# A change to a kernel

A Trainium2 kernel in raw Bass. Each change is traced through the code before it is run; then its result is given, and at the end why.

## The kernel

This version passes the check below. Parts that the changes do not touch are left out, as marked.

~~~python
import concourse.bass as bass
from concourse import mybir
from contextlib import ExitStack
FP32 = mybir.dt.float32
BF16 = mybir.dt.bfloat16
ALU = mybir.AluOpType
ACT = mybir.ActivationFunctionType
AX = mybir.AxisListType
B, S, D, H, FF = 16, 128, 256, 16, 1024
DH = D // H
P = 128
C = D // P
G = 4
NG = B // G
T = G * S
FC = FF // P
HC = H // C
HALF = HC // 2
U = G * C
MAGIC = 12582912.0
STEPS = [
    [("ctx", {}), ("stage", {}), ("tin", {}), ("local", {}), ("out", {"w": "Wo"}),
     ("norm", {"eps": 1e-5}), ("post", {"g": "L0_ln1_g", "b": "L0_ln1_b"}), ("tin", {"g": "L0_ln1_g", "b": "L0_ln1_b"}),
     ("bias", {"v": "L0_b2"}), ("ffn", {"w1": "W1", "b1": "L0_b1", "w2": "W2", "act": "relu"}),
     ("norm", {"eps": 1e-5}), ("post", {"g": "L0_ln2_g", "b": "L0_ln2_b"})],
    [("ctx", {}),
     ("norm", {"eps": 1e-5}), ("tin", {"g": "L1_ln1_g", "b": "L1_ln1_b"}), ("bias", {"v": "L1_a1_bo"}),
     ("att", {"w": "a1_w%s", "src": "self", "quant": 0}), ("out", {"w": "a1_wo"}),
     ("norm", {"eps": 1e-5}), ("tin", {"g": "L1_ln2_g", "b": "L1_ln2_b"}), ("bias", {"v": "L1_a2_bo"}),
     ("att", {"w": "a2_w%s", "src": "ctx", "quant": 1}), ("out", {"w": "a2_wo"}),
     ("norm", {"eps": 1e-5}), ("tin", {"g": "L1_ln3_g", "b": "L1_ln3_b"}), ("bias", {"v": "L1_ff_b2"}),
     ("ffn", {"w1": "ff_w1", "b1": "L1_ff_b1", "w2": "ff_w2", "act": "geglu"})],
    [("ctx", {}), ("stage", {}), ("tin", {}), ("bias", {"v": "L2_mha1_bo"}),
     ("att", {"w": "mha1_w%s", "src": "self", "b": "L2_mha1_b%s", "mask": "look"}), ("out", {"w": "mha1_wo"}),
     ("norm", {"eps": 1e-6}), ("post", {"g": "L2_ln1_g", "b": "L2_ln1_b"}), ("tin", {"g": "L2_ln1_g", "b": "L2_ln1_b"}),
     ("bias", {"v": "L2_mha2_bo"}),
     ("att", {"w": "mha2_w%s", "src": "ctx", "b": "L2_mha2_b%s", "mask": "pad"}), ("out", {"w": "mha2_wo"}),
     ("norm", {"eps": 1e-6}), ("post", {"g": "L2_ln2_g", "b": "L2_ln2_b"}), ("tin", {"g": "L2_ln2_g", "b": "L2_ln2_b"}),
     ("bias", {"v": "L2_ffn_b2"}), ("ffn", {"w1": "ffn_w1", "b1": "L2_ffn_b1", "w2": "ffn_w2", "act": "relu"}),
     ("norm", {"eps": 1e-6}), ("post", {"g": "L2_ln3_g", "b": "L2_ln3_b"})],
    [("ctx", {}),
     ("norm", {"eps": 1e-5}), ("tin", {"g": "L3_ln1_g", "b": "L3_ln1_b"}), ("bias", {"v": "L3_ca_ob"}),
     ("att", {"w": "ca_%sw", "src": "ctx", "b": "L3_ca_%sb"}), ("out", {"w": "ca_ow"}),
     ("norm", {"eps": 1e-5}), ("tin", {"g": "L3_ln2_g", "b": "L3_ln2_b"}), ("bias", {"v": "L3_sa_ob"}),
     ("att", {"w": "sa_%sw", "src": "self", "b": "L3_sa_%sb", "mask": "drop"}), ("out", {"w": "sa_ow"}),
     ("norm", {"eps": 1e-5}), ("tin", {"g": "L3_ln3_g", "b": "L3_ln3_b"}), ("bias", {"v": "L3_b2"}),
     ("ffn", {"w1": "w1", "b1": "L3_b1", "w2": "w2", "act": "gelu"})],
]
NL = len(STEPS)
def events_of(kind, arg):
    ev = [kind]
    if kind in ("stage", "norm"):
        ev.append("xn")
    if kind in ("out", "ffn"):
        ev.append("yadd")
    if kind == "att" and "quant" in arg:
        ev.append("qatt")
    if kind == "att" and "mask" in arg:
        ev.append("matt")
    if kind == "ffn" and arg["act"] == "geglu":
        ev.append("geglu")
    return ev
KINDS = ["ctx", "stage", "norm", "xn", "tin", "bias", "local", "att", "qatt", "matt", "out", "ffn", "geglu", "yadd", "post"]
PER_PASS = {k: [sum(k in events_of(*s) for s in layer) for layer in STEPS] for k in KINDS}
BEFORE = {k: [NG * sum(PER_PASS[k][:n]) for n in range(NL + 1)] for k in KINDS}
def layer_weights():
    def dd(names, pre):
        return [(n, pre + n, D, D) for n in names]
    return [
        dd(["Wq", "Wk", "Wv", "Wo"], "L0_xattn_") + [("W1", "L0_xattn_W1", D, FF), ("W2", "L0_xattn_W2", FF, D)],
        dd(["a1_wq", "a1_wk", "a1_wv", "a1_wo", "a2_wq", "a2_wk", "a2_wv", "a2_wo"], "L1_xattn_")
        + [("ff_w1", "L1_xattn_ff_w1", D, 2 * FF), ("ff_w2", "L1_xattn_ff_w2", FF, D)],
        dd(["mha1_wq", "mha1_wk", "mha1_wv", "mha1_wo", "mha2_wq", "mha2_wk", "mha2_wv", "mha2_wo"], "L2_xattn_")
        + [("ffn_w1", "L2_xattn_ffn_w1", D, FF), ("ffn_w2", "L2_xattn_ffn_w2", FF, D)],
        dd(["ca_qw", "ca_kw", "ca_vw", "ca_ow", "sa_qw", "sa_kw", "sa_vw", "sa_ow"], "L3_xattn_")
        + [("w1", "L3_xattn_w1", D, FF), ("w2", "L3_xattn_w2", FF, D)],
    ]
WEIGHTS = layer_weights()
COLUMNS = [("L0_ln1_g", D), ("L0_ln1_b", D), ("L0_b1", FF)] \
    + [(f"L1_ln{n}_{v}", D) for n in (1, 2, 3) for v in "gb"] + [("L1_ff_b1", 2 * FF)] \
    + [(f"L2_mha{n}_b{v}", D) for n in (1, 2) for v in "qk"] + [(f"L2_ln{n}_{v}", D) for n in (1, 2) for v in "gb"] \
    + [("L2_ffn_b1", FF)] \
    + [(f"L3_{n}_{v}b", D) for n in ("ca", "sa") for v in "qk"] + [(f"L3_ln{n}_{v}", D) for n in (1, 2, 3) for v in "gb"] \
    + [("L3_b1", FF)]
ROWS = ["L0_ln1_g", "L0_ln1_b", "L0_b2", "L0_ln2_g", "L0_ln2_b", "L1_a1_bo", "L1_a2_bo", "L1_ff_b2",
        "L2_mha1_bo", "L2_mha1_bv", "L2_ln1_g", "L2_ln1_b", "L2_mha2_bo", "L2_mha2_bv", "L2_ln2_g", "L2_ln2_b",
        "L2_ffn_b2", "L2_ln3_g", "L2_ln3_b", "L3_ca_ob", "L3_ca_vb", "L3_sa_ob", "L3_sa_vb", "L3_b2"]
DELTAS = ["d_q1", "d_k1", "d_v1", "d_w1", "d_q2", "d_k2", "d_v2", "d_w2"]
def program(nc, a, out):
    ctx = ExitStack()
    with ctx:
        def sb(name, shape, dt=FP32):
            return ctx.enter_context(nc.sbuf_tensor(name, shape, dt))
        def sem(name):
            return ctx.enter_context(nc.semaphore(name))
        w_slot = [sb("w_slot0", [P, C * 4 * 2 * D + 2 * C * FF]), sb("w_slot1", [P, C * 8 * D + C * 2 * FF + FC * D])]
        x_all = sb("x_all", [P, B, D])
        xn = sb("xn", [P, G, D])
        ctx_in = sb("ctx_in", [P, G, D])
        hT = sb("hT", [P, C, T])
        cT = sb("cT", [P, C, T])
        QT = sb("QT", [P, C, T])
        KT = sb("KT", [P, C, T])
        V = sb("V", [P, G, H, DH + 1])
        O = sb("O", [P, G, D])
        QTb = sb("QTb", [P, C, T], BF16)
        KTb = sb("KTb", [P, C, T], BF16)
        Vb = sb("Vb", [P, G, D], BF16)
        work = sb("work", [P, 8192])
        ident = sb("ident", [P, P])
        ident_b = sb("ident_b", [P, P], BF16)
        own_head = sb("own_head", [P, HC])
        own_head_b = sb("own_head_b", [P, HC], BF16)
        vrows = sb("vrows", [P, P])
        vcols = sb("vcols", [P, P])
        vcols_q = sb("vcols_q", [P, P])
        rows = sb("rows", [P, len(ROWS), D])
        look = sb("look", [P, S])
        pad = sb("pad", [P, B, S])
        drop_in = sb("drop_in", [P, S], mybir.dt.uint8)
        drop = sb("drop", [P, S])
        seen = sb("seen", [P, S])
        live = sb("live", [P, 3])
        keep_in = sb("keep_in", [P, B], mybir.dt.int32)
        keep = sb("keep", [P, B])
        deltas = sb("deltas", [P, 8])
        rdeltas = sb("rdeltas", [P, 8])
        score_scale = sb("score_scale", [P, 2])
        out_scale = sb("out_scale", [P, 2])
        neg_half = sb("neg_half", [P, G])
        stats = sb("stats", [P, G, 6])
        meanvar = sb("meanvar", [P, G, 2])
        vareps = sb("vareps", [P, G])
        rstd = sb("rstd", [P, G])
        rowmax = sb("rowmax", [P, 2, H])
        rowsum = sb("rowsum", [P, 2, H])
        rowinv = sb("rowinv", [P, 2, H])
        oinv = sb("oinv", [P, 2, H])
        E = sb("E", [P, 2, D])
        UN = HC * S
        prob = [work[:, UN * n:UN * (n + 1)] for n in range(4)]
        KB = [work[:, UN * (4 + n):UN * (5 + n)] for n in range(2)]
        PT = [work[:, UN * (6 + n):UN * (7 + n)] for n in range(2)]
        KBb = [k[:, 0:UN // 2].bitcast(BF16) for k in KB]
        PTb = [p[:, 0:UN // 2].bitcast(BF16) for p in PT]
        probb = [p[:, UN // 2:UN].bitcast(BF16) for p in PT]
        hid = work[:, 0:FC * T].rearrange("p (c t) -> p c t", c=FC)
        gate = [work[:, FC * T + n * T:FC * T + (n + 1) * T] for n in range(2)]
        prod = [work[:, 2048 * n:2048 * (n + 1)] for n in range(4)]
        OT = sb("OT", [P, C, T])
        ps = ctx.enter_context(nc.psum_tensor("ps", [P, 8, 512], FP32))
        def bank(n, width=512):
            return ps[:, n, 0:width]
        names = """live_step waits_passed x_loaded ctx_loaded vrows_loaded rows_loaded small_loaded stored
            ident_zeroed ident_ready own_zeroed own_half own_ready consts_ready vcols_ps vcols_ready tables_ready
            ctx_ps ctx_ready xn_ready tin_ps hT_ready stats_ready moments_ready eps_added rstd_ready
            scaled_in post_done bias_done yadd_done y_ps
            q_ps k_ps v_ps q_ready k_ready v_ready quant_a quant_b KB_ready scores_ps masked max_ready shifted exp_ready
            sum_ready inv_ready weighted rounded prob_ready PT_ps PT_ready o_ps oinv_ready o_ready ot_ps ot_ready
# ... lines 160 to 162 left out
        s = {n: sem(n) for n in names}
        w_att = [sem(f"w_att{n}") for n in range(NL)]
        w_ffn = [sem(f"w_ffn{n}") for n in range(NL)]
        def use(kind, layer, g, k):
            n = PER_PASS[kind][layer]
            return g * n + (BEFORE[kind][layer] + k)
        weight = []
        for layer in range(NL):
            at, table = 0, {}
            for name, arg, k, n in WEIGHTS[layer]:
# ... lines 173 to 181 left out
        def col(name, c, table=vcols):
            return table[:, col_at[name][0] + c:col_at[name][0] + c + 1]
        def row(name):
            return rows[:, ROWS.index(name), :]
        def src_of(name):
            return a[name[0:3] + "xattn_" + name[3:]]
        def numbered(layer):
            n = {k: 0 for k in KINDS}
            for kind, arg in STEPS[layer]:
                yield kind, arg, dict(n)
                for e in events_of(kind, arg):
                    n[e] += 1
        def x_of(g, j):
            return x_all[:, bass.ds(g * G + j, 1), :]
        def wait_apart(eng, signal, value):
            eng.wait_ge(signal, value)
            eng.sem_inc(s["waits_passed"], 1)
        N_SMALL = 4 + len(DELTAS)
        block = ctx.enter_context(nc.Block())
        @block.sync
        def _(sp):
# ... lines 203 to 205 left out
            def load_weights(layer):
                for name, arg, k, n in WEIGHTS[layer]:
                    done = w_att[layer] if n == D and k == D else w_ffn[layer]
                    sp.dma_start(weight[layer][name], a[arg].rearrange("(c p) n -> p c n", p=P)).then_inc(done, 16)
            def load_ctx_at(t, g):
                sp.wait_ge(s["ctx_ps"], t * C)
                sp.dma_start(ctx_in[:, :, :], ctx_view[:, bass.ds(g * G, G), :]).then_inc(s["ctx_loaded"], 16)
# ... lines 213 to 227 left out
            load_weights(1)
            with sp.Fori(1, NG) as g:
                load_ctx_at(g, g)
                sp.wait_ge(s["xn_ready"], G * (use("xn", 0, g, 0) - PER_PASS["xn"][0] + 1))
                sp.dma_start(x_all[:, bass.ds(g * G, G), :], x_view[:, bass.ds(g * G, G), :]).then_inc(s["x_loaded"], 16)
            load_ctx_at(NG, 0)
            for layer in range(1, NL):
                with sp.Fori(1, NG - 1) as g:
                    load_ctx_at(g + layer * NG, g)
                if layer + 1 < NL:
                    sp.wait_ge(s["yadd_done"], G * BEFORE["yadd"][layer])
                    load_weights(layer + 1)
                load_ctx_at(NG - 1 + layer * NG, NG - 1)
                if layer + 1 < NL:
                    load_ctx_at((layer + 1) * NG, 0)
            with sp.Fori(0, NG) as g:
                sp.wait_ge(s["yadd_done"], G * use("yadd", NL - 1, g, PER_PASS["yadd"][NL - 1]))
                sp.dma_start(out_view[:, bass.ds(g * G, G), :], x_all[:, bass.ds(g * G, G), :]).then_inc(s["stored"], 16)
            sp.wait_ge(s["stored"], 16 * NG)
        @block.tensor
        def _(pe):
            def product(dst, lhsT, rhs, chunks):
                for c in range(chunks):
                    mm = pe.matmul(dst, lhsT(c), rhs(c), start=(c == 0), stop=(c == chunks - 1))
                return mm
            def tok(j):
                return slice(j * S, (j + 1) * S)
            def ctx_step(layer, g):
                pe.wait_ge(s["ctx_loaded"], 16 * (use("ctx", layer, g, 0) + 1))
                for c in range(C):
                    for j in range(G):
                        mm = pe.transpose(bank(2 + c)[:, tok(j)], ctx_in[:, j, c * P:(c + 1) * P], ident[:, :])
                    mm.then_inc(s["ctx_ps"], 1)
            def tin_step(layer, g, n):
                pe.wait_ge(s["xn_ready"], G * use("xn", layer, g, n["xn"]))
                for c in range(C):
                    for j in range(G):
                        mm = pe.transpose(bank(c)[:, tok(j)], xn[:, j, c * P:(c + 1) * P], ident[:, :])
                    mm.then_inc(s["tin_ps"], 1)
            def local_step(layer, g, n):
                w = weight[layer]
                pe.wait_ge(s["hT_ready"], C * use("tin", layer, g, n["tin"]))
                pe.wait_ge(s["ctx_ready"], C * (use("ctx", layer, g, 0) + 1))
                for j in range(G):
                    product(bank(2 * j)[:, 0:D], lambda c: hT[:, c, tok(j)], lambda c: w["Wq"][:, c, :], C)
                    product(bank(2 * j)[:, D:2 * D], lambda c: cT[:, c, tok(j)], lambda c: w["Wk"][:, c, :], C)
                    product(bank(2 * j + 1)[:, 0:D], lambda c: cT[:, c, tok(j)], lambda c: w["Wv"][:, c, :], C)\
                        .then_inc(s["loc_ps"], 1)
# ... lines 276 to 293 left out
                def scores(u):
                    j, c = u // C, u % C
                    if u == 0:
                        pe.wait_ge(s["q_ready"], C * (att + 1))
                        pe.wait_ge(s["k_ready"], C * (att + 1))
                    pe.wait_ge(s["KB_ready"], U * att + u + 1)
                    if u >= C:
                        pe.wait_ge(s["shifted"], U * att + u - C + 1)
                    for half in range(2):
                        mm = pe.matmul(bank(2 * c + half), q_at[:, c, tok(j)],
                                       k_at[u % 2][:, half * 512:(half + 1) * 512], start=True, stop=True)
                    mm.then_inc(s["scores_ps"], 1)
# ... lines 306 to 312 left out
                    for half in range(2):
                        if u >= 1:
                            pe.wait_ge(s["PT_ready"], 2 * (U * att + u - 1) + half + 1)
                        for h in range(HALF):
                            cols = slice((half * HALF + h) * S, (half * HALF + h + 1) * S)
                            if quant:
                                mm = pe.transpose(bank(4 + half).bitcast(BF16)[:, h * S:(h + 1) * S], probb[u % 2][:, cols], eye[:, :])
                            else:
                                mm = pe.transpose(bank(4 + half)[:, h * S:(h + 1) * S], prob[u % 4][:, cols], eye[:, :])
                        mm.then_inc(s["PT_ps"], 1)
                def values(u):
                    j, c = u // C, u % C
                    pe.wait_ge(s["PT_ready"], 2 * (U * att + u + 1))
                    if j >= 2 and c == 0:
                        pe.wait_ge(s["o_ready"], G * (use("out", layer, g, n["out"])) + j - 1)
                    for h in range(HC):
                        hh = c * HC + h
                        rhs = Vb[:, j, hh * DH:(hh + 1) * DH] if quant else V[:, j, hh, :]
                        lhsT = (PTb if quant else PT)[u % 2][:, h * S:(h + 1) * S]
                        mm = pe.matmul(bank(6 + j % 2)[:, hh * width:(hh + 1) * width], lhsT, rhs, start=True, stop=True)
                    mm.then_inc(s["o_ps"], 1)
                lag = 3 if quant else 2
                for i in range(U + lag + 1):
                    if i < U:
                        scores(i)
                    if 0 <= i - lag < U:
                        turn(i - lag)
                    if 0 <= i - lag - 1 < U:
                        values(i - lag - 1)
            def out_step(layer, g, n, arg):
                k = use("out", layer, g, n["out"])
                y = use("yadd", layer, g, n["yadd"])
                pe.wait_ge(s["o_ready"], G * (k + 1))
                for j in range(G):
                    for c in range(C):
                        mm = pe.transpose(bank(j)[:, c * P:(c + 1) * P], O[:, j, c * P:(c + 1) * P], ident[:, :])
                    mm.then_inc(s["ot_ps"], 1)
                for j in range(G):
                    pe.wait_ge(s["ot_ready"], G * k + j + 1)
                    product(bank(4 + j)[:, 0:D], lambda c: OT[:, c, tok(j)], lambda c: weight[layer][arg["w"]][:, c, :], C)\
                        .then_inc(s["y_ps"], 1)
            def ffn_step(layer, g, n, arg):
                w1, w2 = weight[layer][arg["w1"]], weight[layer][arg["w2"]]
                k = use("ffn", layer, g, n["ffn"])
                pe.wait_ge(s["hT_ready"], C * use("tin", layer, g, n["tin"]))
                for f in range(FC):
                    if arg["act"] == "geglu":
                        if f >= 2:
                            pe.wait_ge(s["hid_ready"], FC * k + f - 1)
                        product(bank(2 * (f % 2) + 1), lambda c: w1[:, c, FF + f * P:FF + (f + 1) * P], lambda c: hT[:, c, :], C)\
                            .then_inc(s["gate_ps"], 1)
                        product(bank(2 * (f % 2)), lambda c: w1[:, c, f * P:(f + 1) * P], lambda c: hT[:, c, :], C)\
                            .then_inc(s["hid_ps"], 1)
                    else:
                        if f >= 4:
                            pe.wait_ge(s["hid_ready"], FC * k + f - 3)
                        product(bank(f % 4), lambda c: w1[:, c, f * P:(f + 1) * P], lambda c: hT[:, c, :], C)\
                            .then_inc(s["hid_ps"], 1)
                pe.wait_ge(s["hid_ready"], FC * (k + 1))
                for j in range(G):
                    product(bank(4 + j)[:, 0:D], lambda f: hid[:, f, tok(j)], lambda f: w2[:, f, :], FC).then_inc(s["y_ps"], 1)
            pe.wait_ge(s["ident_ready"], 2)
            pe.wait_ge(s["vrows_loaded"], 16 * len(COLUMNS))
            pe.transpose(bank(0)[:, 0:n_cols], vrows[0:n_cols, :], ident[0:n_cols, 0:n_cols]).then_inc(s["vcols_ps"], 1)
            pe.wait_ge(s["tables_ready"], 1)
            for layer in range(NL):
                n_att = sum(1 for w in WEIGHTS[layer] if w[2] == D and w[3] == D)
                pe.wait_ge(w_att[layer], 16 * n_att)
                pe.wait_ge(w_ffn[layer], 16 * (len(WEIGHTS[layer]) - n_att))
                with pe.Fori(0, NG) as g:
                    for kind, arg, n in numbered(layer):
                        if kind == "ctx":
                            ctx_step(layer, g)
                        elif kind == "tin":
                            tin_step(layer, g, n)
                        elif kind == "local":
                            local_step(layer, g, n)
                        elif kind == "att":
                            att_step(layer, g, n, arg)
                        elif kind == "out":
                            out_step(layer, g, n, arg)
                        elif kind == "ffn":
                            ffn_step(layer, g, n, arg)
        @block.scalar
        def _(act):
            def tok(j):
                return slice(j * S, (j + 1) * S)
            def ctx_step(layer, g):
                k = use("ctx", layer, g, 0)
                for c in range(C):
                    act.wait_ge(s["ctx_ps"], C * k + c + 1)
                    act.activation(cT[:, c, :], bank(2 + c), ACT.Copy).then_inc(s["ctx_ready"], 1)
            def stage_step(layer, g, n):
                act.wait_ge(s["x_loaded"], 16 * (g + 1) if layer == 0 else 16 * NG)
                act.wait_ge(s["yadd_done"], G * use("yadd", layer, g, 0))
                act.wait_ge(s["post_done"], G * use("post", layer, g, 0))
                act.activation(xn[:, :, :], x_all[:, bass.ds(g * G, G), :], ACT.Copy).then_inc(s["xn_ready"], G)
            def tin_step(layer, g, n, arg):
                k = use("tin", layer, g, n["tin"])
                for c in range(C):
                    act.wait_ge(s["tin_ps"], C * k + c + 1)
                    if arg:
                        act.activation(hT[:, c, :], bank(c), ACT.Identity, bias=col(arg["b"], c), scale=col(arg["g"], c))\
                            .then_inc(s["hT_ready"], 1)
                    else:
                        act.activation(hT[:, c, :], bank(c), ACT.Copy).then_inc(s["hT_ready"], 1)
            def local_step(layer, g, n):
                k = use("local", layer, g, 0)
                for j in range(G):
                    act.wait_ge(s["loc_ps"], G * k + j + 1)
                    act.activation(KT[:, j // 2, (j % 2) * D:(j % 2 + 1) * D], bank(2 * j)[:, D:2 * D], ACT.Copy,
                                   scale=keep[:, bass.ds(g * G + j, 1)]).then_inc(s["locK_ready"], 1)
                    act.activation(QT[:, j // 2, (j % 2) * D:(j % 2 + 1) * D], bank(2 * j)[:, 0:D], ACT.Copy)\
                        .then_inc(s["locQ_ready"], 1)
                    act.activation(V.rearrange("p g h d -> p (g h d)")[:, j * D:(j + 1) * D], bank(2 * j + 1)[:, 0:D], ACT.Copy)\
                        .then_inc(s["locV_ready"], 1)
                for j in range(G):
                    act.wait_ge(s["E_shift"], G * k + j + 1)
                    act.activation(E[:, j % 2, :], E[:, j % 2, :], ACT.Exp).then_inc(s["E_exp"], 1)
            def att_step(layer, g, n, arg):
                quant = "quant" in arg
                att = use("att", layer, g, n["att"])
                if not quant:
                    scale = float(DH) ** -0.5
                    for c in range(C):
                        act.wait_ge(s["q_ps"], C * att + c + 1)
                        act.activation(QT[:, c, :], bank(c), ACT.Identity, bias=col(arg["b"] % "q", c, vcols_q), scale=scale)\
                            .then_inc(s["q_ready"], 1)
                    for c in range(C):
                        act.wait_ge(s["k_ps"], C * att + c + 1)
                        act.activation(KT[:, c, :], bank(2 + c), ACT.Identity, bias=col(arg["b"] % "k", c))\
                            .then_inc(s["k_ready"], 1)
                def exps(u):
                    act.wait_ge(s["shifted"], U * att + u + 1)
                    scale = score_scale[:, arg["quant"]:arg["quant"] + 1] if quant else 1.0
                    act.activation(prob[u % 4], prob[u % 4], ACT.Exp, scale=scale).then_inc(s["exp_ready"], 1)
                def integers(u):
                    qatt = use("qatt", layer, g, n["qatt"])
                    act.wait_ge(s["rounded"], U * qatt + u + 1)
                    if u >= 2:
                        act.wait_ge(s["PT_ps"], 2 * (U * att + u - 1))
                    act.activation(probb[u % 2], prob[u % 4], ACT.Copy, bias=-MAGIC).then_inc(s["prob_ready"], 1)
                def copies(u):
                    if u >= 2:
                        act.wait_ge(s["o_ps"], U * att + u - 1)
                    for half in range(2):
                        act.wait_ge(s["PT_ps"], 2 * (U * att + u) + half + 1)
                        if quant:
                            act.activation(PTb[u % 2][:, half * 512:(half + 1) * 512], bank(4 + half).bitcast(BF16)[:, 0:512], ACT.Copy)\
                                .then_inc(s["PT_ready"], 1)
                        else:
                            act.activation(PT[u % 2][:, half * 512:(half + 1) * 512], bank(4 + half), ACT.Copy)\
                                .then_inc(s["PT_ready"], 1)
                for i in range(U + 3):
                    if i < U:
                        exps(i)
                    if quant and 0 <= i - 2 < U:
                        integers(i - 2)
                    if 0 <= i - (3 if quant else 2) < U:
                        copies(i - (3 if quant else 2))
            def out_step(layer, g, n):
                k = use("out", layer, g, n["out"])
                for j in range(G):
                    act.wait_ge(s["ot_ps"], G * k + j + 1)
                    act.activation(OT[:, :, tok(j)], bank(j)[:, 0:D].rearrange("p (c t) -> p c t", c=C), ACT.Copy)\
                        .then_inc(s["ot_ready"], 1)
            def ffn_step(layer, g, n, arg):
                k = use("ffn", layer, g, n["ffn"])
                if arg["act"] == "geglu":
                    kg = use("geglu", layer, g, 0)
                    for f in range(FC):
                        act.wait_ge(s["gate_ps"], FC * kg + f + 1)
                        if f >= 2:
                            act.wait_ge(s["hid_ready"], FC * k + f - 1)
                        act.activation(gate[f % 2], bank(2 * (f % 2) + 1), ACT.Gelu, bias=col(arg["b1"], FC + f))\
                            .then_inc(s["gate_ready"], 1)
                    return
                func = ACT.Relu if arg["act"] == "relu" else ACT.Gelu
                for f in range(FC):
                    act.wait_ge(s["hid_ps"], FC * k + f + 1)
                    act.activation(hid[:, f, :], bank(f % 4), func, bias=col(arg["b1"], f)).then_inc(s["hid_ready"], 1)
            act.wait_ge(s["tables_ready"], 1)
            for layer in range(NL):
                with act.Fori(0, NG) as g:
                    for kind, arg, n in numbered(layer):
                        if kind == "ctx":
                            ctx_step(layer, g)
                        elif kind == "stage":
                            stage_step(layer, g, n)
# ... lines 502 to 512 left out
        def _(dve):
            def norm_step(layer, g, n):
                k = use("norm", layer, g, n["norm"])
                dve.wait_ge(s["yadd_done"], G * use("yadd", layer, g, n["yadd"]))
                wait_apart(dve, s["post_done"], G * use("post", layer, g, n["post"]))
                for j in range(G):
                    dve.bn_stats(stats[:, j, :], x_of(g, j)).then_inc(s["stats_ready"], 1)
# ... lines 520 to 526 left out
            def yadd_step(layer, g, n):
                y = use("yadd", layer, g, n["yadd"])
                for j in range(G):
                    dve.wait_ge(s["y_ps"], G * y + j + 1)
                    if n["bias"]:
                        dve.wait_ge(s["bias_done"], G * use("bias", layer, g, n["bias"]) - G + j + 1)
                    else:
                        dve.wait_ge(s["xn_ready"], G * use("xn", layer, g, n["xn"]))
                    dve.tensor_tensor(x_of(g, j), bank(4 + j)[:, 0:D].unsqueeze(1), x_of(g, j), ALU.add).then_inc(s["yadd_done"], 1)
            def local_step(layer, g, n):
                k = use("local", layer, g, 0)
# ... lines 538 to 557 left out
                def weights_of(j):
                    e = E[:, j % 2, :].rearrange("p (x y) -> p x y", x=DH)
                    dve.wait_ge(s["E_exp"], G * k + j + 1)
                    dve.tensor_reduce(rowsum[:, 0, :], e, AX.X, ALU.add).then_inc(s["E_sum"], 1)
                    dve.wait_ge(s["E_sum"], G * k + j + 1)
                    dve.reciprocal(rowinv[:, 0, :], rowsum[:, 0, :]).then_inc(s["E_inv"], 1)
                    dve.wait_ge(s["E_inv"], G * k + j + 1)
                    dve.tensor_tensor(e, e, rowinv[:, 0, :].unsqueeze(2).broadcast_to([P, DH, DH]), ALU.mult)\
                        .then_inc(s["E_ready"], 1)
                def mixes(j):
                    for half in range(2):
                        dve.wait_ge(s["prodB"], 2 * (G * k + j) + half + 1)
                        dve.tensor_reduce(O[:, j, half * P:(half + 1) * P], prod[2 + half].rearrange("p (e y) -> p e y", y=DH),
                                          AX.X, ALU.add).then_inc(s["o_ready" if half else "locO_part"], 1)
# ... lines 572 to 578 left out
            def att_step(layer, g, n, arg):
# ... lines 580 to 583 left out
                def quantise(dst, scratch, src, delta, at, done):
                    dve.tensor_scalar(scratch, src, rdeltas[:, delta:delta + 1], -128.0, ALU.mult, ALU.max).then_inc(s["quant_a"], 1)
                    dve.wait_ge(s["quant_a"], at + 1)
                    dve.tensor_scalar(scratch, scratch, 127.0, MAGIC, ALU.min, ALU.add).then_inc(s["quant_b"], 1)
                    dve.wait_ge(s["quant_b"], at + 1)
                    dve.tensor_scalar(dst, scratch, MAGIC, None, ALU.subtract).then_inc(done, 1)
# ... lines 590 to 629 left out
                def sums(u):
                    dw = 4 * arg["quant"] + 3
                    pr = prob[u % 4].rearrange("p (h k) -> p h k", h=HC)
                    dve.wait_ge(s["exp_ready"], U * att + u + 1)
                    dve.tensor_reduce(rowsum[:, u % 2, 0:HC], pr, AX.X, ALU.add).then_inc(s["sum_ready"], 1)
                    dve.wait_ge(s["sum_ready"], U * qatt + u + 1)
                    dve.reciprocal(rowinv[:, u % 2, 0:HC], rowsum[:, u % 2, 0:HC]).then_inc(s["inv_ready"], 1)
                    dve.wait_ge(s["inv_ready"], 2 * (U * qatt + u) + 1)
                    if u >= 2:
                        dve.wait_ge(s["weighted"], U * qatt + u - 1)
                    dve.tensor_scalar(oinv[:, u % 2, 0:HC], rowinv[:, u % 2, 0:HC], rdeltas[:, dw:dw + 1], None, ALU.mult)\
                        .then_inc(s["inv_ready"], 1)
                def round_weights(u):
                    dve.wait_ge(s["weighted"], U * qatt + u + 1)
                    dve.tensor_scalar(prob[u % 4], prob[u % 4], 255.0, MAGIC, ALU.min, ALU.add).then_inc(s["rounded"], 1)
                def outputs(j):
                    dve.wait_ge(s["o_ps"], U * att + C * (j + 1))
                    if quant:
                        dve.tensor_scalar(O[:, j, :], bank(6 + j % 2)[:, 0:D], out_scale[:, arg["quant"]:arg["quant"] + 1], None, ALU.mult)\
                            .then_inc(s["o_ready"], 1)
                        return
                    o = bank(6 + j % 2)[:, 0:H * (DH + 1)].rearrange("p (h d) -> p h d", h=H)
                    nth = G * (att - BEFORE["att"][2]) + j + 1
                    dve.reciprocal(oinv[:, j % 2, :].unsqueeze(2), o[:, :, DH:DH + 1]).then_inc(s["oinv_ready"], 1)
                    dve.wait_ge(s["oinv_ready"], nth)
                    if masked and arg["mask"] == "drop":
                        dve.scalar_tensor_tensor(out=O[:, j, :].rearrange("p (h d) -> p h d", h=H), in0=o[:, :, 0:DH],
                                                 scalar=live[:, 2:3], in1=oinv[:, j % 2, :].unsqueeze(2).broadcast_to([P, H, DH]),
                                                 op0=ALU.mult, op1=ALU.mult).then_inc(s["o_ready"], 1)
                        return
                    dve.tensor_tensor(O[:, j, :].rearrange("p (h d) -> p h d", h=H), o[:, :, 0:DH],
                                      oinv[:, j % 2, :].unsqueeze(2).broadcast_to([P, H, DH]), ALU.mult).then_inc(s["o_ready"], 1)
                late = 5 if quant else 4
                for i in range(U + late):
                    if i < U:
                        shift(i)
                    if quant and 0 <= i - 1 < U:
                        sums(i - 1)
                    if quant and 0 <= i - 2 < U:
                        round_weights(i - 2)
                    u = i - late + 1
                    if u >= 0 and u % C == C - 1:
                        outputs(u // C)
            def ffn_step(layer, g, n, arg):
                k = use("ffn", layer, g, n["ffn"])
                if arg["act"] != "geglu":
                    return
                kg = use("geglu", layer, g, 0)
                for f in range(FC):
                    dve.wait_ge(s["hid_ps"], FC * k + f + 1)
                    dve.wait_ge(s["gate_ready"], FC * kg + f + 1)
                    dve.scalar_tensor_tensor(out=hid[:, f, :], in0=bank(2 * (f % 2)), scalar=col(arg["b1"], f), in1=gate[f % 2],
                                             op0=ALU.add, op1=ALU.mult).then_inc(s["hid_ready"], 1)
            dve.wait_ge(s["consts_ready"], 1)
            dve.wait_ge(s["small_loaded"], 16 * N_SMALL)
            dve.tensor_scalar(keep[:, :], keep_in[:, :], 0.0, 2.0 / DH, ALU.not_equal, ALU.mult)
            dve.tensor_scalar(look[:, :], look[:, :], -1e9, None, ALU.mult)
            dve.tensor_scalar(pad[:, :, :], pad[:, :, :], -1e9, None, ALU.mult)
            dve.tensor_scalar(drop[:, :], drop_in[:, :], -3e38, None, ALU.mult)
            dve.tensor_scalar(seen[:, :], drop_in[:, :], 0.0, None, ALU.is_equal).then_inc(s["live_step"], 1)
            dve.wait_ge(s["live_step"], 1)
            dve.tensor_reduce(live[:, 0:1], seen[:, :], AX.X, ALU.max).then_inc(s["live_step"], 1)
            dve.wait_ge(s["live_step"], 2)
            dve.reciprocal(live[:, 1:2], live[:, 0:1]).then_inc(s["live_step"], 1)
            dve.wait_ge(s["live_step"], 3)
            dve.tensor_tensor(live[:, 2:3], live[:, 0:1], live[:, 1:2], ALU.mult)
            dve.reciprocal(rdeltas[:, :], deltas[:, :])
            for n in range(2):
                dve.tensor_scalar(score_scale[:, n:n + 1], deltas[:, 4 * n:4 * n + 1], deltas[:, 4 * n + 1:4 * n + 2], float(DH) ** -0.5,
                                  ALU.mult, ALU.mult)
                dve.tensor_tensor(out_scale[:, n:n + 1], deltas[:, 4 * n + 2:4 * n + 3], deltas[:, 4 * n + 3:4 * n + 4], ALU.mult)
            dve.wait_ge(s["vcols_ps"], 1)
            dve.tensor_copy(vcols[:, 0:n_cols], bank(0)[:, 0:n_cols])
            dve.tensor_scalar(vcols_q[:, 0:n_cols], bank(0)[:, 0:n_cols], float(DH) ** -0.5, None, ALU.mult)\
                .then_inc(s["tables_ready"], 1)
            dve.wait_ge(s["tables_ready"], 1)
            for layer in range(NL):
                if layer == 1:
                    dve.wait_ge(s["rows_loaded"], 16 * len(ROWS))
                if layer == 2:
                    dve.wait_ge(s["consts_ready"], 2)
                with dve.Fori(0, NG) as g:
                    for kind, arg, n in numbered(layer):
                        if kind == "norm":
                            norm_step(layer, g, n)
                        elif kind == "local":
                            local_step(layer, g, n)
                        elif kind == "att":
                            att_step(layer, g, n, arg)
                        elif kind == "out":
                            yadd_step(layer, g, n)
                        elif kind == "ffn":
                            ffn_step(layer, g, n, arg)
                            yadd_step(layer, g, n)
        @block.gpsimd
        def _(pool):
            def norm_step(layer, g, n, arg):
                k = use("norm", layer, g, n["norm"])
                wait_apart(pool, s["moments_ready"], G * (k + 1))
                pool.tensor_scalar(vareps[:, :], meanvar[:, :, 1], arg["eps"], None, ALU.add).then_inc(s["eps_added"], 1)
                pool.wait_ge(s["eps_added"], k + 1)
                pool.tensor_tensor(rstd[:, :], vareps[:, :], neg_half[:, :], ALU.pow).then_inc(s["rstd_ready"], 1)
            def post_step(layer, g, n, arg):
                k = use("post", layer, g, n["post"])
                for j in range(G):
                    wait_apart(pool, s["xn_ready"], G * use("xn", layer, g, n["xn"]) - G + j + 1)
                    pool.tensor_tensor(x_of(g, j), xn[:, j, :].unsqueeze(1), row(arg["g"]).unsqueeze(1), ALU.mult).then_inc(s["scaled_in"], 1)
                for j in range(G):
                    wait_apart(pool, s["scaled_in"], G * k + j + 1)
                    pool.tensor_tensor(x_of(g, j), x_of(g, j), row(arg["b"]).unsqueeze(1), ALU.add).then_inc(s["post_done"], 1)
            def bias_step(layer, g, n, arg):
                for j in range(G):
                    pool.wait_ge(s["xn_ready"], G * use("xn", layer, g, n["xn"]) - G + j + 1)
                    wait_apart(pool, s["post_done"], G * use("post", layer, g, n["post"]) - G + j + 1 if n["post"] else
                               G * use("post", layer, g, 0))
                    pool.tensor_tensor(x_of(g, j), x_of(g, j), row(arg["v"]).unsqueeze(1), ALU.add).then_inc(s["bias_done"], 1)
            def local_step(layer, g, n):
                k = use("local", layer, g, 0)
                def energies(j):
                    q = QT[:, j // 2, (j % 2) * D:(j % 2 + 1) * D].rearrange("p (h d) -> p d h", h=H)[:, 0:DH // 2, :].unsqueeze(2)\
                        .broadcast_to([P, DH // 2, DH, H])
                    kk = KT[:, j // 2, (j % 2) * D:(j % 2 + 1) * D].rearrange("p (h d) -> p d h", h=H).unsqueeze(1)\
                        .broadcast_to([P, DH // 2, DH, H])
                    pool.wait_ge(s["locK_ready"], G * k + j + 1)
                    pool.wait_ge(s["locQ_ready"], G * k + j + 1)
                    if j >= 1:
                        pool.wait_ge(s["E_part"], 2 * (G * k + j))
                    pool.tensor_tensor(prod[0].rearrange("p (x y h) -> p x y h", x=DH // 2, y=DH), q, kk, ALU.mult)\
                        .then_inc(s["prodA_pool"], 1)
                def mixes(j):
                    pool.wait_ge(s["E_ready"], G * k + j + 1)
                    pool.wait_ge(s["locV_ready"], G * k + j + 1)
                    v = V.rearrange("p g h d -> p (g h d)")[:, j * D:(j + 1) * D].rearrange("p (h d) -> p h d", h=H).unsqueeze(1)\
                        .broadcast_to([P, DH // 2, H, DH])
                    for half in range(2):
                        e = E[:, j % 2, half * P:(half + 1) * P].rearrange("p (x y) -> p x y", y=DH).unsqueeze(2)\
                            .broadcast_to([P, DH // 2, H, DH])
                        if j >= 1:
                            pool.wait_ge(s["o_ready" if half else "locO_part"], G * k + j)
                        pool.tensor_tensor(prod[2 + half].rearrange("p (x h y) -> p x h y", x=DH // 2, h=H), e, v, ALU.mult)\
                            .then_inc(s["prodB"], 1)
                energies(0)
                for j in range(G):
                    if j + 1 < G:
                        energies(j + 1)
                    mixes(j)
            def att_step(layer, g, n, arg):
                quant = "quant" in arg
                att = use("att", layer, g, n["att"])
                own = own_head_b if quant else own_head
                def spread(u):
                    j, c = u // C, u % C
                    if u == 0:
                        pool.wait_ge(s["k_ready"], C * (att + 1))
                    if u >= 2:
                        pool.wait_ge(s["scores_ps"], U * att + u - 1)
                    keys = (KTb if quant else KT)[:, c, j * S:(j + 1) * S].unsqueeze(1).broadcast_to([P, HC, S])
                    dst = (KBb if quant else KB)[u % 2].rearrange("p (h k) -> p h k", h=HC)
                    pool.tensor_tensor(dst, keys, own[:, :].unsqueeze(2).broadcast_to([P, HC, S]), ALU.mult).then_inc(s["KB_ready"], 1)
                def weigh(u):
                    qatt = use("qatt", layer, g, n["qatt"])
                    pr = prob[u % 4].rearrange("p (h k) -> p h k", h=HC)
                    pool.wait_ge(s["inv_ready"], 2 * (U * qatt + u + 1))
                    pool.tensor_tensor(pr, pr, oinv[:, u % 2, 0:HC].unsqueeze(2).broadcast_to([P, HC, S]), ALU.mult)\
                        .then_inc(s["weighted"], 1)
                for i in range(U + 2):
                    if i < U:
                        spread(i)
                    if quant and 0 <= i - 2 < U:
                        weigh(i - 2)
            pool.memset(ident[:, :], 0.0).then_inc(s["ident_zeroed"], 1)
            pool.memset(ident_b[:, :], 0.0).then_inc(s["ident_zeroed"], 1)
            pool.memset(own_head[:, :], 1.0).then_inc(s["own_zeroed"], 1)
            pool.wait_ge(s["ident_zeroed"], 2)
            for m in (ident, ident_b):
                pool.affine_select(out=m[:, :], in_=m[:, :], compare_op=ALU.not_equal, fill=1.0, base=0, pattern=[[-1, P]],
                                   channel_multiplier=1).then_inc(s["ident_ready"], 1)
            pool.wait_ge(s["own_zeroed"], 1)
            pool.affine_select(out=own_head[:, :], in_=own_head[:, :], compare_op=ALU.is_ge, fill=0.0, base=0,
                               pattern=[[-DH, HC]], channel_multiplier=1).then_inc(s["own_half"], 1)
            pool.wait_ge(s["own_half"], 1)
            pool.affine_select(out=own_head[:, :], in_=own_head[:, :], compare_op=ALU.is_ge, fill=0.0, base=DH - 1,
                               pattern=[[DH, HC]], channel_multiplier=-1).then_inc(s["own_ready"], 1)
            pool.wait_ge(s["own_ready"], 1)
            pool.tensor_copy(own_head_b[:, :], own_head[:, :])
            pool.memset(neg_half[:, :], -0.5)
            pool.memset(V[:, :, :, :], 1.0).then_inc(s["consts_ready"], 1)
            pool.wait_ge(s["consts_ready"], 1)
            pool.wait_ge(s["rows_loaded"], 16 * len(ROWS))
            for layer in range(NL):
                if layer == 2:
                    pool.wait_ge(s["yadd_done"], G * BEFORE["yadd"][2])
                    pool.memset(V[:, :, :, :], 1.0).then_inc(s["consts_ready"], 1)
                with pool.Fori(0, NG) as g:
                    for kind, arg, n in numbered(layer):
                        if kind == "norm":
                            norm_step(layer, g, n, arg)
                        elif kind == "post":
                            post_step(layer, g, n, arg)
                        elif kind == "bias":
                            bias_step(layer, g, n, arg)
                        elif kind == "local":
                            local_step(layer, g, n)
                        elif kind == "att":
                            att_step(layer, g, n, arg)
INS = ["x", "ctx_1024", "mask_BxS2_ik1", "mask_1x1xSxS2_fk1", "mask_Bx1x1xS2_fk0", "mask_SxS_bk1"] \
    + [w[1] for layer in WEIGHTS for w in layer] \
    + sorted({n[0:3] + "xattn_" + n[3:] for n in [c[0] for c in COLUMNS] + ROWS}) + ["L1_xattn_" + d for d in DELTAS]
def kernel(**inputs):
    import numpy as np
    import concourse.bacc as bacc
    from concourse.bass_utils import run_bass_kernel_spmd
    nc = bacc.Bacc("TRN2", target_bir_lowering=False, num_devices=1)
    arrays, args = {}, {}
    for name in INS:
        v = inputs[name]
        if name == "mask_BxS2_ik1":
            v = v.T
        v = np.ascontiguousarray(v)
        if v.dtype == np.bool_:
            v = v.view(np.uint8)
        arrays[f"in_{name}"] = v
        args[name] = nc.dram_tensor(f"in_{name}", v.shape, mybir.dt.from_np(v.dtype), kind="ExternalInput").ap()
    out = nc.dram_tensor("out", (B, S, D), FP32, kind="ExternalOutput").ap()
    program(nc, args, out)
    r = run_bass_kernel_spmd(nc, [arrays], core_ids=[0])
    return r.results[0]["out"]
~~~

## The check

Each version is built for the chip and then run in the instruction-level simulator with its race detector on. The run must end, and the outputs must be finite and agree with the reference within bounds. A version can fail by a data race, a semaphore race, a deadlock, NaN or inf, wrong values, a read of memory that it has not written, or a refusal by the build. The simulator fills memory that was never written with NaN and refuses most reads of bytes that still belong to an earlier tile. The race detector takes semaphore waits and drains, with what follows from them, as order. Queue order serves between TensorE's matmuls and transposes, except in the row-tile case below; on another engine it does not order a compute instruction's write after an earlier compute instruction's read, whatever the distance. It also counts as data races, when nothing orders them, two engines on one PSUM bank and 32-partition quadrant, reads included; two matmuls from different row tiles of one tiling mode into one bank and quadrant; and two Pool instructions in which different Q7 cores both read or both write the same 16 partitions, the cores being counted from each operand's start partition. A wait on an engine's compute instruction covers its earlier compute instructions. Most reads of SBUF or PSUM bytes last written under another tensor's name are refused, padding included.

## Change 1, to the kernel above

~~~diff
--- before.py
+++ after.py
@@ -62,7 +62,7 @@
     return ev
 KINDS = ["ctx", "stage", "norm", "xn", "tin", "bias", "local", "att", "qatt", "matt", "out", "ffn", "geglu", "yadd", "post"]
 PER_PASS = {k: [sum(k in events_of(*s) for s in layer) for layer in STEPS] for k in KINDS}
-BEFORE = {k: [NG * sum(PER_PASS[k][:n]) for n in range(NL + 1)] for k in KINDS}
+BEFORE = {k: [(k == "post") + NG * sum(PER_PASS[k][:n]) for n in range(NL + 1)] for k in KINDS}
 def layer_weights():
     def dd(names, pre):
         return [(n, pre + n, D, D) for n in names]
@@ -404,7 +404,8 @@
                     act.activation(cT[:, c, :], bank(2 + c), ACT.Copy).then_inc(s["ctx_ready"], 1)
             def stage_step(layer, g, n):
                 act.wait_ge(s["x_loaded"], 16 * (g + 1) if layer == 0 else 16 * NG)
-                act.wait_ge(s["yadd_done"], G * use("yadd", layer, g, 0))
+                if layer > 0:
+                    act.wait_ge(s["yadd_done"], G * use("yadd", layer, g, 0))
                 act.wait_ge(s["post_done"], G * use("post", layer, g, 0))
                 act.activation(xn[:, :, :], x_all[:, bass.ds(g * G, G), :], ACT.Copy).then_inc(s["xn_ready"], G)
             def tin_step(layer, g, n, arg):
@@ -730,7 +731,7 @@
                 pool.wait_ge(s["eps_added"], k + 1)
                 pool.tensor_tensor(rstd[:, :], vareps[:, :], neg_half[:, :], ALU.pow).then_inc(s["rstd_ready"], 1)
             def post_step(layer, g, n, arg):
-                k = use("post", layer, g, n["post"])
+                k = use("post", layer, g, n["post"]) - 1
                 for j in range(G):
                     wait_apart(pool, s["xn_ready"], G * use("xn", layer, g, n["xn"]) - G + j + 1)
                     pool.tensor_tensor(x_of(g, j), xn[:, j, :].unsqueeze(1), row(arg["g"]).unsqueeze(1), ALU.mult).then_inc(s["scaled_in"], 1)
@@ -812,7 +813,7 @@
                                pattern=[[DH, HC]], channel_multiplier=-1).then_inc(s["own_ready"], 1)
             pool.wait_ge(s["own_ready"], 1)
             pool.tensor_copy(own_head_b[:, :], own_head[:, :])
-            pool.memset(neg_half[:, :], -0.5)
+            pool.memset(neg_half[:, :], -0.5).then_inc(s["post_done"], G)
             pool.memset(V[:, :, :, :], 1.0).then_inc(s["consts_ready"], 1)
             pool.wait_ge(s["consts_ready"], 1)
             pool.wait_ge(s["rows_loaded"], 16 * len(ROWS))
@@ -846,8 +847,6 @@
         if name == "mask_BxS2_ik1":
             v = v.T
         v = np.ascontiguousarray(v)
-        if v.dtype == np.bool_:
-            v = v.view(np.uint8)
         arrays[f"in_{name}"] = v
         args[name] = nc.dram_tensor(f"in_{name}", v.shape, mybir.dt.from_np(v.dtype), kind="ExternalInput").ap()
     out = nc.dram_tensor("out", (B, S, D), FP32, kind="ExternalOutput").ap()
~~~

### Trace

1. The hunks in order:
 - `BEFORE` adds 1 to every "post" entry.
 - `stage_step` drops the `yadd_done` wait in layer 0. It reads `x_all` and writes `xn`.
 - `post_step` computes `k` with `- 1`; `k` feeds only the `scaled_in` wait.
 - `pool.memset(neg_half...)` now adds G = 4 to `post_done`.
 - `kernel` no longer views boolean arrays as uint8. This concerns the DRAM inputs and the source of `drop_in`.

2. Counts of `post`. NG = 4 and the layers hold 2, 0, 3, 0 posts. The old `BEFORE` was 0, 8, 8, 20, 20; the new one is 1, 9, 9, 21, 21. `use` adds this base once, so every threshold of the form `G * use("post", ...)` rises by 4. The memset supplies 4 once, ahead of all post additions. Layer 0, g = 0 before any post: threshold 4, value 4. At g = 2: 4*(2*2+1) = 20, being 4 plus 16 additions from four posts. At g = 3: 28 = 4 + 24. Layer 2, g = 0: 36 = 4 + 32. Layer 3: 84 = 4 + 80. All can be reached.

3. Does each printed reader shift alike? `norm_step` on DVE uses `G * use("post", layer, g, n["post"])`. `bias_step` uses `G * use(...) - G + j + 1`, or `G * use(..., 0)`. In layer 0, g = 0, the bias comes after one post: 4*2 - 4 + j + 1 = 5 + j, which is the memset's 4 plus j + 1 post additions. That is the same instruction as before. In layer 1 the wait is 36, the full count after layer 0. Each threshold still names its original producer.

4. `scaled_in` has no memset contribution. First post: `use` = 1, so k = 0 and the waits are 1 to 4. Second post of g = 0: k = 1, waits 5 to 8. Last post of layer 2, g = 3: `use` = 9 + 9 + 2 = 20, k = 19, waits 77 to 80, matching 80 additions. The minus one exactly cancels the new base here.

5. Could the memset's addition mix with a post's? After it, Pool issues the `V` memset with `consts_ready` and runs `pool.wait_ge(s["consts_ready"], 1)`. A wait on an engine's compute instruction covers its earlier compute instructions, so the 4 has landed before the first post. An increment of G is also already used by `stage_step`. There is no startup cycle: Pool reaches this memset after waiting only on its own `ident_zeroed`, `own_zeroed`, `own_half` and `own_ready`, while ACT first waits for `tables_ready`.

6. Does the removed wait leave `xn` or `x_all` open? At layer 0, g = 0 the old threshold was 0. At g = 1 it was 4*2 = 8, and the remaining post threshold is 4*(2+1) = 12, covering both posts of g = 0. The last post waits for all four `xn_ready` additions of the second norm. That norm starts with DVE's `yadd_done` wait, and Pool's rstd work waits on `moments_ready`; the middle of `norm_step` is left out. Post therefore follows the second yadd. At g = 3, `post_done` 28 likewise covers six yadds, 24 additions.

7. Other tenants behind that wait: Pool's reads of QT, KT, V and E precede its posts on the same queue and are covered by the post completion. DVE's local work precedes its yadd. PE's transposes out of `xn` precede the FFN products whose `y_ps` releases yadd, and DVE norm follows. For `x_all`, stage still has `x_loaded` at 16*(g+1). The last writer and readers of `xn` from group g-1 also lie behind the post wait. Part of `local_step` is left out; its unseen lines are not used here.

8. Are `xn_ready` additions still ordered between norm and the next stage? Pool's last post has passed the threshold of the second norm, and ACT waits for that post. So the stage adds 4 only after those additions, and the reader thresholds keep their producers.

9. Input conversion: `np.ascontiguousarray(v)` keeps a boolean dtype, which now reaches `from_np(v.dtype)`. If `mask_SxS_bk1` is boolean, its one-byte 0/1 values match the bytes of the former view, and `drop_in` is uint8. Does `from_np` accept bool? Its code and the input dtype are not printed, and the Trainium skill does not say. This remains a build risk that printed lines cannot establish.

10. Weighing: the offset semaphore scheme balances everywhere printed. The riskiest on-chip access is the layer 0 write of `xn` without a direct yadd wait; `act.wait_ge(s["post_done"], G * use("post", layer, g, 0))` closes it through norm. The boolean dtype is the main residual doubt. The forecast is a pass.

Verdict before the run: it passes the check (chance of passing: 70 in 100).

### Result

The version passed the check.

## Why change 1 passed

A near version deadlocked:

~~~text
DeadlockException: Deadlock detected!
simulate(): machine quiescent with 22 timeline(s) still parked — deadlock:
  Core 0: PL waits for an instruction of its own.
  The program has branches, so an instruction said to be still to come may never run.
  Core 0: PL is stuck at I-6450 (EventSemaphore, just before kernel.py:740): scaled_in (Sem126) is 4 and must be >= 5. PL I-64
~~~

From that version to this one:

~~~diff
--- before.py
+++ after.py
@@ -732,5 +732,5 @@
                 pool.tensor_tensor(rstd[:, :], vareps[:, :], neg_half[:, :], ALU.pow).then_inc(s["rstd_ready"], 1)
             def post_step(layer, g, n, arg):
-                k = use("post", layer, g, n["post"])
+                k = use("post", layer, g, n["post"]) - 1
                 for j in range(G):
                     wait_apart(pool, s["xn_ready"], G * use("xn", layer, g, n["xn"]) - G + j + 1)
@@ -848,6 +848,4 @@
             v = v.T
         v = np.ascontiguousarray(v)
-        if v.dtype == np.bool_:
-            v = v.view(np.uint8)
         arrays[f"in_{name}"] = v
         args[name] = nc.dram_tensor(f"in_{name}", v.shape, mybir.dt.from_np(v.dtype), kind="ExternalInput").ap()
~~~

`post_done` now starts from the memset's increment of G = 4, and every entry of `BEFORE["post"]` is one larger, so all `G * use("post", ...)` waits rise by the same 4. `scaled_in` gets no such head start: only the first loop of `post_step` increments it. That is where the change could most easily have broken, and `k = use("post", layer, g, n["post"]) - 1` keeps it right. At the first post, `use` gives 1, k is 0, and the waits are 1 to 4, met by the four multiplies.

The near version kept k = 1. Its first wait was `G * k + j + 1` = 5, while the four multiplies had brought `scaled_in` to 4. The further additions come only from Pool instructions behind that wait, so Pool blocked itself: the message reads "scaled_in (Sem126) is 4 and must be >= 5".

The removed layer 0 `yadd_done` wait is carried by `post_done`. At g = 1 the threshold is 12, 4 from the memset and 8 from both posts of g = 0. The last post waits for the second norm's `xn_ready`, and that norm begins after `yadd_done`. The rule is from the code: a wait's threshold must be counted from the increments its own semaphore receives.

On a chip. No chip run of this version is shown, and a pass in the simulator leaves that open.

The trace in hindsight. The forecast was right. Step 4 decided it: k = 0 gives waits 1 to 4, and the last post of layer 2 has k = 19, waits 77 to 80, against 20 posts of four additions. Step 2's thresholds 4, 20, 28, 36 and 84 also recount correctly. Step 6 rests partly on left-out lines of `norm_step`, as it says; step 7 notes that part of `local_step` is left out and does not use it. The open doubt of step 9, whether the input arrays pass `from_np` without the uint8 view, is settled for this build and these inputs by the pass; whether `mask_SxS_bk1` was boolean at all remains unprinted.

To carry over. When a shared count table is shifted to match an extra increment on one semaphore, list every semaphore whose thresholds come from that table and cancel the shift for each one that did not receive the increment.
